# A change to a kernel

A Trainium2 kernel in raw Bass. Each change is traced through the code before it is run; then its result is given, and at the end why.

## The inputs

The reference program's inputs, by name, type and shape:

~~~text
x: float32 [4, 256, 128]
ctx_1024: float32 [4, 1601, 128]
L0_attn_Wq: float32 [128, 128]
L0_attn_Wk: float32 [128, 128]
L0_attn_Wv: float32 [128, 128]
L0_attn_Wb: float32 [4, 128]
L0_attn_conv_q: float32 [128, 4]
L0_attn_conv_k: float32 [128, 4]
L0_attn_conv_v: float32 [128, 4]
L0_attn_fir_s: float32 [4, 32, 3]
L0_attn_fir_m: float32 [4, 32, 15]
L0_attn_fir_l: float32 [4, 32, 63]
L0_attn_gate_w: float32 [4, 5, 128]
L0_attn_gate_b: float32 [4, 5]
L0_attn_log_temp: float32 [4, 1]
L0_attn_eps_param: float32 [4, 1]
L0_attn_norm_w: float32 [32]
L0_attn_Wo: float32 [128, 128]
L0_xattn_w_cq: float32 [128]
L0_xattn_b_cq: float32 []
L0_xattn_w_c: float32 [128]
L0_xattn_b_c: float32 []
L0_xattn_w_q: float32 [128]
L0_xattn_b_q: float32 []
L0_xattn_W_l: float32 [128, 512]
L0_xattn_b_l: float32 [128]
L0_ffn_gamma: float32 [128]
L0_ffn_beta: float32 [128]
L0_ffn_Wg: float32 [8, 128]
L0_ffn_bg: float32 [8]
L0_ffn_W1: float32 [8, 512, 128]
L0_ffn_b1: float32 [8, 512]
L0_ffn_W2: float32 [8, 128, 512]
L0_ffn_b2: float32 [8, 128]
L1_attn_w_qkv: float32 [128, 384]
L1_attn_b_qkv: float32 [384]
L1_attn_w_out: float32 [128, 128]
L1_attn_b_out: float32 [128]
L1_xattn_g_norm: float32 [128]
L1_xattn_null_kv: float32 [2, 64]
L1_xattn_Wq: float32 [128, 1024]
L1_xattn_Wkv: float32 [128, 2048]
L1_xattn_q_scale: float32 [64]
L1_xattn_k_scale: float32 [64]
L1_xattn_Wout: float32 [1024, 128]
L1_xattn_g_out: float32 [128]
L1_ffn_gate_w: float32 [128, 24]
L1_ffn_gate_b: float32 [24]
L1_ffn_w1: float32 [24, 128, 512]
L1_ffn_b1: float32 [24, 512]
L1_ffn_w2: float32 [24, 512, 128]
L1_ffn_b2: float32 [24, 128]
L2_attn_W_disp: float32 [128, 256]
L2_attn_W_val: float32 [128, 128]
L2_attn_rel_pos_emb: float32 [64, 16]
L2_attn_W_strain: float32 [16, 16]
L2_attn_W_pos: float32 [16, 16]
L2_attn_W_bond: float32 [16, 1]
L2_attn_W_dmg: float32 [16, 16]
L2_attn_b_dmg: float32 [16]
L2_attn_W_dmg_out: float32 [16, 1]
L2_attn_b_dmg_out: float32 [1]
L2_attn_W_cproj: float32 [128, 128]
L2_xattn_Wq: float32 [128, 128]
L2_xattn_bq: float32 [128]
L2_xattn_Wk: float32 [128, 128]
L2_xattn_bk: float32 [128]
L2_xattn_Wv: float32 [128, 128]
L2_xattn_bv: float32 [128]
L2_xattn_Wo: float32 [128, 128]
L2_xattn_bo: float32 [128]
L2_ffn_Wqkv: float32 [6, 128, 3072]
L2_ffn_q_scale: float32 [6, 64]
L2_ffn_k_scale: float32 [6, 64]
L2_ffn_Wo: float32 [6, 1024, 128]
L2_ffn_ln_g: float32 [6, 128]
L2_ffn_ln_b: float32 [6, 128]
L2_ffn_W1: float32 [6, 128, 682]
L2_ffn_b1: float32 [6, 682]
L2_ffn_W2: float32 [6, 341, 128]
L2_ffn_b2: float32 [6, 128]
L3_attn_Wr: float32 [128, 128]
L3_attn_Wk: float32 [128, 128]
L3_attn_Wv: float32 [128, 128]
L3_attn_Ww: float32 [128, 128]
L3_attn_Wo: float32 [128, 128]
L3_xattn_Wq1: float32 [16, 128, 8]
L3_xattn_bq1: float32 [16, 8]
L3_xattn_Wk1: float32 [16, 128, 8]
L3_xattn_bk1: float32 [16, 8]
L3_xattn_Wv1: float32 [16, 128, 8]
L3_xattn_bv1: float32 [16, 8]
L3_xattn_Wo1: float32 [128, 128]
L3_xattn_bo1: float32 [128]
L3_xattn_Wq2: float32 [16, 128, 8]
L3_xattn_bq2: float32 [16, 8]
L3_xattn_Wk2: float32 [16, 128, 8]
L3_xattn_bk2: float32 [16, 8]
L3_xattn_Wv2: float32 [16, 128, 8]
L3_xattn_bv2: float32 [16, 8]
L3_xattn_Wo2: float32 [128, 128]
L3_xattn_bo2: float32 [128]
L3_ffn_w_up: float32 [512, 128]
L3_ffn_w_down: float32 [128, 512]
~~~

## The kernel

This version passes the check below. Parts that the changes do not touch are left out, as marked.

~~~python
from contextlib import ExitStack
import numpy as np
import concourse.bass as bass
from concourse import mybir
F32 = mybir.dt.float32
U32 = mybir.dt.uint32
ALU = mybir.AluOpType
ACT = mybir.ActivationFunctionType
AX = mybir.AxisListType
P = 128
B = 4
T = 256
D = 128
NT = B * T // P
TB = T // P
S = 1601
BANK = 512
class Counter:
    def __init__(self, place, name, per=1, ahead=0):
        self.sem = place.semaphore(name)
        self.per, self.ahead = per, ahead
    def nth(self, n, it=0):
        return it * self.per + (n + self.ahead)
# ... lines 24 to 34 left out
    def sbuf(self, name, shape, dt=F32):
        return self.ctx.enter_context(self.nc.sbuf_tensor(f"{self.name}_{name}", shape, dt))
# ... lines 37 to 41 left out
    def counter(self, name, per=1, ahead=0):
        return Counter(self, name, per, ahead)
class Model:
    def __init__(self, nc, ctx, dram):
        place = Place(nc, ctx, "model")
        self.nc, self.dram, self.place = nc, dram, place
# ... lines 48 to 57 left out
    def sbuf(self, name, shape, dt=F32):
        return self.ctx.enter_context(self.m.nc.sbuf_tensor(f"{self.name}_{name}", shape, dt))
    def counter(self, name):
        return self.m.place.counter(f"{self.name}_{name}")
# ... lines 62 to 66 left out
        place = Place(nc, ctx, "load")
# ... lines 68 to 91 left out
def post_norm(m, early, last=False):
# ... lines 93 to 95 left out
    with ExitStack() as ctx:
        place = Place(nc, ctx, "norm")
# ... lines 98 to 100 left out
        shift = place.sbuf("shift", [P, NT])
# ... lines 102 to 180 left out
        place = Place(nc, ctx, "rows")
# ... lines 182 to 227 left out
CH = T // 32
# ... lines 229 to 251 left out
FIRS = ((0, 3), (1, 15), (5, 63))
FIR_SETS = 21
def delta_project(m, early, kT, kqT, vbT, gates, total):
    nc = m.nc
    H = 4
    Q, K, V, BETA = 0, 1, 2, 3
    with ExitStack() as ctx:
        place = Place(nc, ctx, "proj")
# ... lines 260 to 310 left out
        at = {V: ps[0][:, 0:2, :], K: ps[0][:, 2:4, :], Q: ps[1][:, 0:2, :], BETA: ps[1][:, 2:4, :]}
# ... lines 312 to 334 left out
        def _(pe):
# ... lines 336 to 355 left out
            def filtered(f, half, sets):
                first, taps = FIRS[f]
# ... lines 358 to 396 left out
        def _(act):
            act.activation(xpad[:, :, 3:], by_batch(m.XT[:, :]), ACT.Copy).then_inc(padded.sem, 1)
# ... lines 399 to 525 left out
def delta_inverse(m, kT, kqT, vbT, u, k, wT, attnT):
    nc = m.nc
    H = 4
    LEVELS = 5
    with ExitStack() as ctx:
        place = Place(nc, ctx, "tiles")
# ... lines 532 to 539 left out
        vb = place.sbuf("vb", [P, CH, P])
# ... lines 541 to 623 left out
        def _(act):
            for i, (to, v) in enumerate(((k, ps[0][:, 0:2, :]), (kb, ps[1][:, 0:2, :]), (vb, ps[1][:, 2:4, :]))):
                act.wait_ge(turned.sem, turned.nth(i + 1))
                act.activation(to[:, :, :].rearrange("p c x -> p (c x)"), v.rearrange("p k x -> p (k x)"), ACT.Copy).then_inc(rows_taken.sem, 1)
            for g in range(2):
                act.wait_ge(grams_made.sem, grams_made.nth(g + 1))
                act.activation(by32(raw, g), out_of(g, 0, P), ACT.Copy).then_inc(raw_ready.sem, 1)
            for s in range(1, LEVELS):
                for g in range(2):
                    act.wait_ge(M_made.sem, M_made.nth(2 * (s - 1) + g + 1))
                    act.activation(inv[:, 4 * g:4 * g + 4, :], ps[g][:, :, 2 * P:3 * P], ACT.Copy)
                    act.activation(by32(M1, g), out_of(g, 0, P), ACT.Copy).then_inc(M_ready.sem, 1)
# ... lines 636 to 664 left out
def delta_scan(m, kqT, k, u, wT, attnT, gates, total):
    nc = m.nc
    H = 4
    with ExitStack() as ctx:
        place = Place(nc, ctx, "scan")
# ... lines 670 to 746 left out
        def _(act):
            act.wait_ge(o_made.sem, o_made.nth(CH))
            act.activation(delta[:, :, :].rearrange("p (t c) d -> p c t d", c=4),
                           ps_w[:, :, 32:32 + 2 * P].rearrange("p c (t d) -> p c t d", d=P), ACT.Copy).then_inc(o_taken.sem, 1)
# ... lines 751 to 762 left out
        def _(dve):
# ... lines 764 to 776 left out
            later = delta[:, 1:, :].rearrange("p c (h d) -> p c h d", d=32)
# ... lines 778 to 797 left out
NORM_RANGE = float(2 ** 20)
# ... lines 799 to 805 left out
    for to, source in loads:
# ... lines 807 to 810 left out
def context_attention(m, early, QT, OT, neg_max, scale=1.0, choose=0, w=None, cols=None, out_bias=None, wq=None):
# ... lines 812 to 836 left out
    with ExitStack() as ctx:
        place = Place(nc, ctx, "context")
        keys, w_in, first_in = early.keys, early.w_in, early.first_in
        rows = place.sbuf("rows", [P, 2, KC, D + 1])
        KT = place.sbuf("KT", [P, 2, S]) if choose else keys
        probs = place.sbuf("probs", [P, 2, S])
        rest = place.sbuf("rest", [P, 2, S]) if choose else None
# ... lines 844 to 958 left out
        def _(act):
            act.wait_ge(w_in.sem, w_in.nth(16 * early.small))
            for e in plan:
# ... lines 962 to 965 left out
                elif kind == "k":
                    c0, c1 = PIECES[i]
                    act.activation(KT[:, n % 2, c0:c1], full(act, e)[:, 0:c1 - c0], ACT.Identity, bias=cols[:, 1:2]).then_inc(taken.sem, 1)
# ... lines 969 to 971 left out
                elif kind == "t":
                    slot = full(act, e)
                    lo, hi = GROUPS[i]
                    if hi < KC:
                        act.activation(PT[:, n % 2, lo:hi, :].rearrange("p c x -> p (c x)"), slot, ACT.Copy).then_inc(taken.sem, 1)
                    else:
                        act.activation(PT[0:LAST, n % 2, lo, :], slot[0:LAST, 0:P], ACT.Copy).then_inc(taken.sem, 1)
                elif kind == "v":
                    act.wait_ge(inv_ready.sem, inv_ready.nth(n + 1))
                    act.activation(O[:, n % 2, :], ps_o[:, 0:D], ACT.Copy, scale=inv[:, n:n + 1]).then_inc(o_taken.sem, 1)
                elif kind == "ot":
                    act.wait_ge(ot_made.sem, ot_made.nth(n + 1))
                    act.activation(OT[:, n * P:(n + 1) * P], ps_t[:, 0:P], ACT.Copy).then_inc(ot_taken.sem, 1)
# ... lines 985 to 987 left out
        def _(pool):
            pool.memset(rows[:, :, :, D:D + 1], 1.0).then_inc(ones_ready.sem, 1)
            if choose:
                for n in range(NT):
# ... lines 992 to 995 left out
                    pool.tensor_tensor(probs[:, n % 2, :], probs[:, n % 2, :], rest[:, n % 2, :], ALU.mult).then_inc(masked.sem, 1)
# ... lines 997 to 1040 left out
def bidaf(m, early):
    nc = m.nc
    with ExitStack() as outer:
# ... lines 1044 to 1049 left out
        with ExitStack() as ctx:
# ... lines 1051 to 1103 left out
            def _(act):
# ... lines 1105 to 1107 left out
                act.activation(m.Y[:, :, :], ps_y[:, :, :].rearrange("p h (t d) -> p (h t) d", d=D), ACT.Copy).then_inc(first_taken.sem, 1)
# ... lines 1109 to 1159 left out
    early.before = early.sbuf("before", [P, P])
    early.below = early.sbuf("below", [P, E, E])
    early.own = early.sbuf("own", [P, 1])
# ... lines 1163 to 1181 left out
def moe(m, early, name, E, normed):
    nc = m.nc
    F = 512
    FC = F // P
    HALVES = B * T // BANK
    PAIRS = 2 * B * T
# ... lines 1188 to 1195 left out
    with ExitStack() as ctx:
        place = Place(nc, ctx, "moe")
# ... lines 1198 to 1203 left out
        number, before, below, own, spare, home = early.number, early.before, early.below, early.own, early.spare, early.home
# ... lines 1205 to 1208 left out
        at = place.sbuf("at", [P, NT, 8], U32)
        atf = place.sbuf("atf", [P, NT, 8])
        gate = place.sbuf("gate", [P, NT, 2])
        first = place.sbuf("first", [P, NT, E])
# ... lines 1213 to 1215 left out
        slot = place.sbuf("slot", [P, NT, 2])
# ... lines 1217 to 1326 left out
        def _(dve):
# ... lines 1328 to 1375 left out
            dve.tensor_tensor(both[:, :, :], first[:, :, :], second[:, :, :], ALU.add).then_inc(both_ready.sem, 1)
# ... lines 1377 to 1414 left out
            dve.tensor_scalar(chosen[:, :], expert[:, :], own[:, 0:1], None, ALU.is_equal).then_inc(chosen_ready.sem, 1)
# ... lines 1416 to 1436 left out
            dve.tensor_tensor(first[:, :, :], first[:, :, :], second[:, :, :], ALU.add).then_inc(gates_ready.sem, 1)
# ... lines 1438 to 1491 left out
        def _(pe):
# ... lines 1493 to 1531 left out
            def up(t):
# ... lines 1533 to 1540 left out
            def down(t):
# ... lines 1542 to 1570 left out
def early_narrow(m, early, a):
    H, G, K = 4, 4, a.keys
# ... lines 1573 to 1576 left out
    early.wo = early.sbuf("wo", [P, D])
# ... lines 1578 to 1598 left out
def narrow_attention(m, early, a, qsrc, result=None, following=None):
    nc = m.nc
    H, DH, G = 4, 8, 4
    K = a.keys
# ... lines 1603 to 1609 left out
    if a.context:
        pieces = [(0, 512), (512, 1024), (1024, 1536)]
        rest = (1536, K)
# ... lines 1613 to 1629 left out
    def context_events():
# ... lines 1631 to 1639 left out
        def put(at, key, *e):
            later = [p for p in places if p >= at]
# ... lines 1642 to 1692 left out
    with ExitStack() as ctx:
        place = Place(nc, ctx, "narrow")
        qk, cols, wv, wo, rows = early.qk, early.cols, early.wv, early.wo, early.rows
# ... lines 1696 to 1765 left out
        def _(sp):
# ... lines 1767 to 1769 left out
            if following is not None:
# ... lines 1771 to 1773 left out
                for h in range(H):
                    for k in range(2):
                        sp.dma_start(following.KQ[32 * h + DH:32 * h + DH + 1, k, :, 0:S], m.dram["c_ones"]).then_inc(following.ones_in.sem, 16)
            if a.context:
                for b in range(B):
# ... lines 1779 to 1782 left out
                    for g in range(G):
                        for h in range(H):
                            at = DH * (H * g + h)
                            sp.dma_start(KQ[32 * h:32 * h + DH, b % 2, g, :], close[at:at + DH, :]).then_inc(KQ_in[b % 2].sem, 16)
# ... lines 1787 to 1914 left out
        def _(act):
# ... lines 1916 to 1918 left out
            for e in plan:
# ... lines 1920 to 1948 left out
                elif kind == "take":
# ... lines 1950 to 1952 left out
                    act.activation(OTx[:, :], ps_o[:, 0:T], ACT.Copy).then_inc(pv_taken.sem, 1)
# ... lines 1954 to 2043 left out
    early.wo = early.sbuf("wo", [P, 8, D])
    early.null = early.sbuf("null", [P, 2, 256])
    early.gains = early.sbuf("gains", [P, 2])
# ... lines 2047 to 2062 left out
        place = Place(nc, ctx, "cosine")
# ... lines 2064 to 2067 left out
def wide_attention(m, early, xnT):
    nc = m.nc
    K = S + 1
# ... lines 2071 to 2132 left out
    with ExitStack() as ctx:
        place = Place(nc, ctx, "wide")
        wq, wk, wv, wo = early.wq, early.wk, early.wv, early.wo
        null, gains, source = early.null, early.gains, early.source
# ... lines 2137 to 2162 left out
        taken_act = place.counter("taken_act")
# ... lines 2164 to 2173 left out
        def wait_taken(engine, e):
            engine.wait_ge(taken_by(e).sem, taken_by(e).nth(side_rank[e]))
        def wait_made(engine, e):
            i = rank[e] % RING
            engine.wait_ge(made[i].sem, made[i].nth(rank[e] // RING + 1))
# ... lines 2179 to 2209 left out
        def _(pe):
            pe.wait_ge(cleared.sem, cleared.nth(2))
            pe.wait_ge(w_in.sem, w_in.nth(16 * 6))
            for e in plan:
                kind, n, i = e
                if kind in ("s1", "s2"):
                    s, pair, tile = n // 4, n % 4 // 2, n % 2
                    if n % 4 == 0 and kind == "s1":
                        wait_taken(pe, ("kt", s, KU - 1))
                        wait_taken(pe, ("qt", s, 0))
# ... lines 2220 to 2301 left out
        def _(act):
            act.preload_act_table_set("natural_log_exp_and_others")
            act.wait_ge(cleared.sem, cleared.nth(2))
            for e in plan:
                kind, n, i = e
                if kind in ("k", "q"):
# ... lines 2308 to 2310 left out
                    act.activation(raw[0:rows, u, 0:wide], bank[0:rows, 0:wide], ACT.Copy).then_inc(taken.sem, 1)
                elif kind == "v" and not by_dve(e):
# ... lines 2313 to 2316 left out
                    act.activation(V[0:rows, n % 2, 2 * i:2 * i + many, :], bank[0:rows, 0:wide].rearrange("p (c v) -> p c v", v=256), ACT.Copy)\
                       .then_inc(taken.sem, 1)
                elif kind == "kt":
# ... lines 2320 to 2322 left out
                    act.activation(KQ[:, n % 2, :, 2 * i * P:2 * i * P + wide],
                                   bank[:, 0:2 * many * P].rearrange("p (a c) -> p a c", a=2)[:, :, 0:wide], ACT.Copy).then_inc(taken.sem, 1)
                elif kind == "root":
# ... lines 2326 to 2344 left out
                elif kind == "turn" and not by_dve(e):
                    to, src, taken = take_turn(act, e)
                    act.activation(to, src, ACT.Copy).then_inc(taken.sem, 1)
                elif kind == "take":
# ... lines 2349 to 2351 left out
                    act.activation(OT[:, n // 4 % 2, n % 4, :], bank[:, 0:P], ACT.Copy).then_inc(taken.sem, 1)
# ... lines 2353 to 2382 left out
        def _(dve):
            dve.wait_ge(w_in.sem, w_in.nth(16 * 6))
            dve.tensor_scalar(gains[:, 0:1], gains[:, 0:1], gains[:, 1:2], 8.0 * NORM_RANGE, ALU.mult, ALU.mult)
            dve.drain().then_inc(cleared.sem, 1)
            dve.wait_ge(cleared.sem, cleared.nth(2))
            for e in plan:
                kind, n, i = e
                if kind == "sum":
# ... lines 2391 to 2398 left out
                elif kind == "root":
# ... lines 2400 to 2408 left out
                elif kind == "qt":
                    bank, taken = full(dve, e)
                    dve.tensor_scalar(KQ[:, n % 2, :, K:], bank[:, :].rearrange("p (a c) -> p a c", a=2), gains[:, 0:1], None, ALU.mult)\
# ... lines 2412 to 2444 left out
                elif kind == "wo":
# ... lines 2446 to 2455 left out
        place = Place(nc, ctx, "rows")
# ... lines 2457 to 2489 left out
def normed_columns(m, early, xnT):
    nc = m.nc
    with ExitStack() as ctx:
        place = Place(nc, ctx, "normed")
# ... lines 2494 to 2505 left out
        def _(dve):
# ... lines 2507 to 2520 left out
            for half in range(2):
                dve.wait_ge(turned.sem, turned.nth(half + 1))
                cols = slice(half * BANK, (half + 1) * BANK)
# ... lines 2524 to 2549 left out
def peridynamic(m, early):
    nc = m.nc
    J = 64
    H = 16
    E = 16
    G = 2
# ... lines 2556 to 2574 left out
def peridynamic_project(m, early, moved, value, pos, mask, b_out):
    nc = m.nc
    G, J, PAD = 2, 64, 63
    with ExitStack() as ctx:
        place = Place(nc, ctx, "project")
# ... lines 2580 to 2595 left out
        def _(pe):
            pe.wait_ge(w_in.sem, w_in.nth(16 * 6))
            for n, (what, i, half) in enumerate(jobs):
                cols = slice(half * BANK, (half + 1) * BANK)
# ... lines 2600 to 2613 left out
        def _(dve):
            dve.memset(moved[:, :, :, :, 0:PAD], 0.0)
            dve.memset(value[:, :, 0:PAD], 0.0)
            for n, (what, i, half) in enumerate(jobs):
                dve.wait_ge(product_ready.sem, product_ready.nth(n + 1))
                cols = slice(half * BANK, (half + 1) * BANK)
                batches = slice(2 * half, 2 * half + 2)
# ... lines 2621 to 2630 left out
def peridynamic_bonds(m, moved, pos, b_dmg, logits, damage):
    nc = m.nc
    G, J, PAD, JB = 2, 64, 63, 16
# ... lines 2634 to 2645 left out
    def first(jb):
# ... lines 2647 to 2650 left out
    rank = [sum(by_pool(k) == by_pool(i) for k in range(i + 1)) for i in range(NU)]
    with ExitStack() as ctx:
        place = Place(nc, ctx, "bonds")
# ... lines 2654 to 2669 left out
        def sides(i):
            g, jb, p, c = units[i]
            j, t0 = jb * JB + 4 * c + p, first(jb)
# ... lines 2673 to 2704 left out
        def _(act):
            act.preload_act_table(ACT.Gelu)
            act.wait_ge(cleared.sem, cleared.nth(1))
            for kind, i in plan:
                if kind == "unit":
                    g, jb, p, c = units[i]
                    j, t0 = jb * JB + 4 * c + p, first(jb)
# ... lines 2712 to 2718 left out
                elif kind == "take":
                    g, jb = blocks[i]
                    t0 = first(jb)
# ... lines 2722 to 2724 left out
                    for k in range(2):
                        for half in range(2):
                            ins = act.activation(rows[:, k, 2 * half:2 * half + 2, t0:T],
                                                 ps[:, k, half, 0:2 * (T - t0)].rearrange("p (b t) -> p b t", b=2), ACT.Copy)
                    ins.then_inc(rows_taken.sem, 1)
        @block.tensor
        def _(pe):
            pe.wait_ge(out4_in.sem, out4_in.nth(16))
            for kind, i in plan:
                if kind == "unit":
                    g, jb, p, c = units[i]
                    t0 = first(jb)
# ... lines 2737 to 2753 left out
def peridynamic_gather(m, mask, b_out, weights, damage, value):
    nc = m.nc
    J, H, JB = 64, 16, 8
# ... lines 2757 to 2760 left out
    with ExitStack() as ctx:
        place = Place(nc, ctx, "gather")
# ... lines 2763 to 2796 left out
        def first(jb):
# ... lines 2798 to 2816 left out
        def _(pe):
# ... lines 2818 to 2837 left out
            def spread_out(n):
# ... lines 2839 to 2845 left out
                t0 = first(jb)
                for r in range(2):
                    row = slice(64 * q + 32 * r, 64 * q + 32 * r + 32)
# ... lines 2849 to 2852 left out
            def add(n):
# ... lines 2854 to 2857 left out
                t0 = first(jb)
                for s in range(2):
                    c = 2 * (n % 2) + s
                    for r in range(4):
                        row = slice(32 * r, 32 * r + 32)
# ... lines 2863 to 2896 left out
        def _(act):
# ... lines 2898 to 2901 left out
            def take(n, t, k):
                act.wait_ge(w_turned.sem, w_turned.nth(n + 1))
                act.activation(turn_of(k, t), ps_w[:, n % 4, :].rearrange("p (b t) -> p b t", b=4), ACT.Copy)\
                   .then_inc(wT_act.sem, 1)
            for t in range(HALF):
                act.wait_ge(shifted_dve.sem, shifted_dve.nth(t + 1))
                act.activation(weights[:, t, :, :], weights[:, t, :, :], ACT.Exp).then_inc(exp_ready.sem, 1)
                act.activation(damage[:, HALF + t, :, :], damage[:, HALF + t, :, :], ACT.Copy, scale=-10.0).then_inc(scaled.sem, 1)
# ... lines 2910 to 2918 left out
            for half in range(2):
# ... lines 2920 to 2922 left out
                for r in range(4):
                    ins = act.activation(sums[:, r, :], ps_o[:, r, :], ACT.Copy)
# ... lines 2925 to 2950 left out
        def _(dve):
            def shift(t):
# ... lines 2953 to 2971 left out
            shift(0)
            shift(1)
            for t in range(HALF - 2):
                invert(t)
                shift(t + 2)
# ... lines 2977 to 2981 left out
            for n, (half, jb, o, q) in enumerate(units):
# ... lines 2983 to 2989 left out
                t0 = first(jb)
# ... lines 2991 to 3017 left out
        place = Place(m.nc, ctx, "topk")
# ... lines 3019 to 3022 left out
WIN = 32
def early_local(m, early):
    DH, FC = 64, 3
    FP = FC * P
    early.factors = early.sbuf("factors", [P, TB, 4, DH])
    early.mask = early.sbuf("mask", [P, TB, DH])
    early.wqkv = early.sbuf("wqkv", [P, 2, 3072])
    early.wo = early.sbuf("wo", [P, 2, 8, D])
    early.gains = early.sbuf("gains", [P, 2, 4, DH])
    early.up = early.sbuf("up", [P, 2, 2 * FP + 2 * FC + 3])
    early.down = early.sbuf("down", [P, 2, FC, D])
    early.tables_in = early.counter("tables_in")
    early.qkv_in = [early.counter(f"qkv_in{i}") for i in range(2)]
    early.gains_in = [early.counter(f"gains_in{i}") for i in range(2)]
    early.out_in = [early.counter(f"out_in{i}") for i in range(2)]
    early.gate_in = [early.counter(f"gate_in{i}") for i in range(2)]
    early.load(early.qkv_in[0], early.wqkv[:, 0, :], m.dram["L2_ffn_qkv"][0, :, :])
    early.load(early.tables_in, early.factors[:, :, :, :], m.dram["c_factors"])
    early.load(early.gains_in[0], early.gains[:, 0, :, :], m.dram["L2_ffn_gains"][0:1, :, :].broadcast_to([P, 4, DH]))
    early.load(early.tables_in, early.mask[:, :, :], m.dram["L2_ffn_mask"])
    early.load(early.out_in[0], early.wo[:, 0, :, :], m.dram["L2_ffn_out"][0, :, :, :])
    early.load(early.gate_in[0], early.up[:, 0, :], m.dram["L2_ffn_up"][0, :, :])
    early.load(early.gate_in[0], early.down[:, 0, :, :], m.dram["L2_ffn_down"][0, :, :, :])
def local_transformer(m, early):
    with ExitStack() as ctx:
        place = Place(m.nc, ctx, "layers")
# ... lines 3049 to 3051 left out
def local_layers(m, early, Z):
    nc = m.nc
    LAYERS = 6
    H, DH, PAIRS = 16, 64, 8
    SLOTS = 4
    ROUNDS = LAYERS * NT
    GROUPS = LAYERS * B
    FC = 3
    FP = FC * P
    BIAS = 2 * FP
# ... lines 3062 to 3075 stand in the diff
    OF_GROUP = ("xs", "gm", "ga", "gb", "gv", "gx", "gd", "sh")
    def exists(e):
        kind, n = e
        if kind == "table":
            return n < LAYERS
        if kind == "xs":
            return 0 <= n < GROUPS - B
# ... lines 3083 to 3089 stand in the diff
    def last_round(g):
        return 2 * g + 1
    with ExitStack() as ctx:
        place = Place(nc, ctx, "local")
        xs = place.sbuf("xs", [P, B, WIN + T])
        KT = place.sbuf("KT", [P, 8, 2, WIN + T])
        factors, mask, wqkv, wo, gains, up, down = early.factors, early.mask, early.wqkv, early.wo, early.gains, early.up, early.down
        tables_in, qkv_in, gains_in, out_in, gate_in = early.tables_in, early.qkv_in, early.gains_in, early.out_in, early.gate_in
        eps = place.sbuf("eps", [P, 1])
        table = place.sbuf("table", [P, 2, TB, 4, DH])
        sq = place.sbuf("sq", [P, 2, H, DH])
        turn1 = place.sbuf("turn1", [P, 2, 2, H, DH])
# ... lines 3102 to 3108 stand in the diff
        inv = place.sbuf("inv", [P, 2, PAIRS, 2])
        PT = place.sbuf("PT", [P, PAIRS, P])
        O = place.sbuf("O", [P, PAIRS, 2, DH])
        OT = place.sbuf("OT", [P, PAIRS, P])
        shifted = place.sbuf("shifted", [P, T])
        centred = place.sbuf("centred", [P, T])
# ... lines 3115 to 3123 left out
        taken_act = place.counter("taken_act")
# ... lines 3125 to 3129 left out
        rotated = place.counter("rotated")
        masked_ready = place.counter("masked_ready")
        lowered = place.counter("lowered")
        probs_ready = place.counter("probs_ready")
        shifted_ready = place.counter("shifted_ready")
        squares_ready = place.counter("squares_ready")
# ... lines 3136 to 3141 stand in the diff
            engine.wait_ge(made[r % SLOTS].sem, made[r % SLOTS].nth(r // SLOTS + 1))
        def full(engine, e):
            wait_made(engine, e)
            return ps[rank[e] % SLOTS]
        def wait_taken(engine, e):
            side = taken_dve if e[0] in BY_DVE else taken_act
            engine.wait_ge(side.sem, side.nth(side_rank[e]))
        def empty(pe, e):
            r = rank[e]
            if r >= SLOTS:
                wait_taken(pe, units[r - SLOTS])
            return ps[r % SLOTS], made[r % SLOTS]
        def wait_layer(engine, arrived, l, many=1):
            engine.wait_ge(arrived[l % 2].sem, arrived[l % 2].nth(16 * many * (l // 2 + 1)))
        def of_heads(v):
            return v.rearrange("p i c -> p (i c)").rearrange("p (h d) -> p h d", d=DH)
        def tokens(g):
# ... lines 3159 to 3179 stand in the diff
            for e in plan:
                kind, n = e
                if e not in rank:
                    continue
                l, b, u = n // NT, n % NT // TB, n % TB
                if kind in OF_GROUP:
                    l, b = n // B, n % B
                i = l % 2
                if kind == "q":
                    if n % NT == 0:
                        wait_layer(pe, qkv_in, l)
                    if u == 0:
                        pe.wait_ge(xs_ready.sem, xs_ready.nth(2 if l == 0 else 2 + 2 * ((l - 1) * B + b + 1)))
                elif kind in ("qt", "kt"):
                    pe.wait_ge(rotated.sem, rotated.nth(2 * n + 1 + (kind == "qt")))
                elif kind == "s":
                    wait_taken(pe, ("qt", n))
# ... lines 3197 to 3203 stand in the diff
                elif kind == "wo":
                    if n % NT == 0:
                        wait_layer(pe, out_in, l)
                    wait_taken(pe, ("ot", n))
                elif kind == "gm":
                    pe.wait_ge(shifted_ready.sem, shifted_ready.nth(2 * n + 2))
                elif kind == "gv":
                    pe.wait_ge(squares_ready.sem, squares_ready.nth(n + 1))
                elif kind == "ga":
                    if b == 0:
                        wait_layer(pe, gate_in, l, 2)
                    pe.wait_ge(xn_ready.sem, xn_ready.nth(n + 1))
                elif kind == "gd":
                    wait_taken(pe, ("gb", n))
                slot, ready = empty(pe, e)
                if kind in ("q", "k"):
                    at = (kind == "k") * H * DH
# ... lines 3221 to 3232 stand in the diff
                    v = v.rearrange("p h d -> p (h d)") if kind in ("qt", "kt") else v.rearrange("p a h d -> p (a h d)")
                    for p in range(PAIRS):
                        mm = pe.transpose(slot[:, p // 4, (p % 4) * P:(p % 4 + 1) * P], v[:, p * P:(p + 1) * P], m.ident[:, :])
                elif kind in ("s", "o"):
                    for p in range(PAIRS):
                        for j in range(4):
                            w = 4 * u + j
# ... lines 3240 to 3246 stand in the diff
                    for p in range(PAIRS):
                        mm = pe.matmul(slot[:, 0, 0:P], wo[:, i, p, :], OT[:, p, :], start=(p == 0), stop=(p == PAIRS - 1))
                elif kind == "gm":
                    mm = pe.matmul(slot[:, 0, 0:T], m.ones[:, :], shifted[:, :], start=True, stop=True)
                elif kind == "gv":
                    mm = pe.matmul(slot[:, 0, 0:T], m.ones[:, :], squares[:, :], start=True, stop=True)
                elif kind in ("ga", "gb"):
                    for j, f in enumerate((0, 1) if kind == "ga" else (2,)):
                        for side in range(2):
                            mm = pe.matmul(slot[:, side, j * T:(j + 1) * T], up[:, i, side * FP + f * P:side * FP + (f + 1) * P], centred[:, :],
                                           start=True, stop=True, skip_group_check=True)
                elif kind == "gd":
                    for f in range(FC):
                        mm = pe.matmul(slot[:, 0, 0:T], down[:, i, f, :], h[:, f, :], start=(f == 0), stop=(f == FC - 1))
                mm.then_inc(ready.sem, 1)
        @block.scalar
        def _(act):
            act.preload_act_table_set("natural_log_exp_and_others")
            act.activation(xs[0:D // 2, :, WIN:], m.XT[0:D // 2, :].rearrange("p (b t) -> p b t", t=T), ACT.Copy).then_inc(xs_ready.sem, 1)
            act.wait_ge(cleared.sem, cleared.nth(1))
            for e in plan:
# ... lines 3268 to 3277 left out
                elif kind == "root":
                    if ("ga", (n - 6) // 2) in rank and n % 2 == 0:
# ... lines 3280 to 3284 left out
                elif kind in ("qt", "pt", "ot"):
                    slot = full(act, e)
                    to = {"qt": QT, "pt": PT, "ot": OT}[kind]
                    if n >= 1:
                        wait_made(act, ({"qt": "s", "pt": "o", "ot": "wo"}[kind], n - 1))
                    act.activation(to[:, :, :].rearrange("p a c -> p (a c)"), slot[:, :, :].rearrange("p i c -> p (i c)"), ACT.Copy)\
                       .then_inc(taken_act.sem, 1)
                elif kind == "kt":
                    slot = full(act, e)
                    if u == 0 and n >= 2 * TB:
                        wait_made(act, ("s", n - TB - 1))
# ... lines 3296 to 3307 stand in the diff
                       .then_inc(probs_ready.sem, 1)
                elif kind == "sh":
                    wait_taken(act, ("wo", last_round(n)))
                    act.activation(shifted[0:D // 2, :], Z[0:D // 2, tokens(n)], ACT.Copy).then_inc(shifted_ready.sem, 1)
                elif kind == "gv":
                    slot = full(act, e)
                    act.activation(rstd[:, :], slot[:, 0, 0:T], ACT.Ln, bias=eps[:, 0:1], scale=1.0 / D).then_inc(taken_act.sem, 1)
                    act.drain()
                    act.activation(rstd[:, :], rstd[:, :], ACT.Exp, scale=-0.5).then_inc(rstd_ready.sem, 1)
                elif kind in ("ga", "gb"):
                    if kind == "ga" and b == 0:
                        wait_layer(act, gate_in, l, 2)
                    slot = full(act, e)
                    for j, f in enumerate((0, 1) if kind == "ga" else (2,)):
                        a = act.activation(gate[:, f, :], slot[:, 1, j * T:(j + 1) * T], ACT.Gelu, bias=up[:, i, BIAS + FC + f:BIAS + FC + f + 1])
                    a.then_inc(gelu_ready.sem, 1)
                elif kind == "xs":
                    wait_taken(act, ("gd", n))
                    act.activation(xs[0:D // 2, b, WIN:], Z[0:D // 2, tokens(n)], ACT.Copy).then_inc(xs_ready.sem, 1)
        @block.gpsimd
        def _(pool):
# ... lines 3329 to 3334 stand in the diff
                if kind in ("q", "k"):
                    j = int(kind == "k")
                    wait_taken(pool, e)
                    pool.tensor_tensor(turn1[:, n % 2, j, :, :], turn1[:, n % 2, j, :, :], turn2[:, j, :, :], ALU.add)
                    if j:
                        pool.drain().then_inc(added.sem, 1)
                elif kind in ("root", "rest"):
                    j = int(kind == "root")
# ... lines 3343 to 3345 left out
                    by = ss[:, n % 2, j, :].rearrange("p (h o) -> p h o", o=1).broadcast_to([P, H, DH])
                    pool.tensor_tensor(v, v, by, ALU.mult).then_inc(rotated.sem, 1)
                elif kind == "s":
                    pool.wait_ge(masked_ready.sem, masked_ready.nth(n + 1))
                    v = masked[:, n % 2, :, :, :].rearrange("p h a d -> p (h a) d")
                    over = top[:, n % 2, :, :].rearrange("p h (a o) -> p (h a) o", o=1).broadcast_to([P, H, DH])
# ... lines 3352 to 3356 left out
        def _(dve):
            def make_table(l):
                wait_layer(dve, gains_in, l)
                dve.tensor_tensor(table[:, l % 2, :, :, :], factors[:, :, :, :],
                                  gains[:, l % 2, :, :].rearrange("p (o c) d -> p o c d", o=1).broadcast_to([P, TB, 4, DH]), ALU.mult)\
                   .then_inc(table_ready.sem, 1)
            dve.memset(xs[D // 2:, :, WIN:WIN + 1], 0.0)
            dve.memset(shifted[D // 2:, 0:1], 0.0)
            dve.wait_ge(cleared.sem, cleared.nth(1))
            dve.tensor_copy(xs[D // 2:, :, WIN + 1:], m.XT[D // 2:, :].rearrange("p (b t) -> p b t", t=T)[:, :, 0:T - 1]).then_inc(xs_ready.sem, 1)
# ... lines 3367 to 3370 left out
            for e in plan:
# ... lines 3372 to 3378 left out
                elif kind in ("q", "k"):
# ... lines 3380 to 3387 left out
                    dve.tensor_tensor(turn1[:, n % 2, j, :, :], v, factor(0, 0, DH), ALU.mult)
                    dve.tensor_tensor(turn2[:, j, :, 0:32], v[:, :, 32:], factor(1, 0, 32), ALU.mult)
                    dve.tensor_tensor(turn2[:, j, :, 32:], v[:, :, 0:32], factor(1, 32, 64), ALU.mult).then_inc(taken_dve.sem, 1)
                elif kind == "sum":
# ... lines 3392 to 3395 left out
                elif kind == "s":
                    slot = full(dve, e)
                    both = masked[:, n % 2, :, :, :].rearrange("p h a d -> p (h a) d")
                    dve.tensor_tensor(both, of_heads(slot[:, :, :]),
                                      mask[:, u, :].rearrange("p (o d) -> p o d", o=1).broadcast_to([P, H, DH]), ALU.add)\
# ... lines 3401 to 3403 left out
                elif kind == "exp":
# ... lines 3405 to 3410 left out
                elif kind == "o":
                    slot = full(dve, e)
                    if n >= 1:
                        wait_made(dve, ("ot", n - 1))
                    dve.tensor_tensor(O[:, :, :, :].rearrange("p a h d -> p h a d"),
                                      slot[:, :, :].rearrange("p h (a d) -> p h a d", d=DH),
                                      inv[:, n % 2, :, :].rearrange("p a (h o) -> p h a o", o=1).broadcast_to([P, 2, PAIRS, DH]), ALU.mult)\
                       .then_inc(taken_dve.sem, 1)
                elif kind == "wo":
# ... lines 3420 to 3429 left out
                elif kind == "gx":
                    if b == 0:
                        wait_layer(dve, gate_in, l, 2)
                    dve.wait_ge(rstd_ready.sem, rstd_ready.nth(n + 1))
                    dve.scalar_tensor_tensor(out=centred[:, :], in0=centred[:, :], scalar=up[:, i, NORM:NORM + 1], in1=rstd[:, :], op0=ALU.mult, op1=ALU.mult)
                    dve.drain()
                    dve.tensor_scalar(centred[:, :], centred[:, :], up[:, i, NORM + 1:NORM + 2], None, ALU.add).then_inc(xn_ready.sem, 1)
                elif kind in ("ga", "gb"):
                    dve.wait_ge(gelu_ready.sem, gelu_ready.nth(2 * n + 1 + (kind == "gb")))
                    slot = ps[rank[e] % SLOTS]
                    for j, f in enumerate((0, 1) if kind == "ga" else (2,)):
                        a = dve.scalar_tensor_tensor(out=h[:, f, :], in0=slot[:, 0, j * T:(j + 1) * T], scalar=up[:, i, BIAS + f:BIAS + f + 1],
                                                     in1=gate[:, f, :], op0=ALU.add, op1=ALU.mult)
                    a.then_inc(taken_dve.sem, 1)
                elif kind == "gd":
# ... lines 3445 to 3447 left out
                    dve.scalar_tensor_tensor(out=to, in0=slot[:, 0, 0:T], scalar=up[:, i, NORM + 2:NORM + 3], in1=to, op0=ALU.add, op1=ALU.add)\
                       .then_inc(taken_dve.sem, 1)
                elif kind == "xs":
                    dve.drain()
                    dve.tensor_copy(xs[D // 2:, b, WIN + 1:], Z[D // 2:, n % B * T:(n % B + 1) * T - 1]).then_inc(xs_ready.sem, 1)
# ... lines 3453 to 3460 left out
def linear_recurrence(m, early):
    nc = m.nc
    HALVES = B * T // BANK
    with ExitStack() as ctx:
        place = Place(nc, ctx, "recur")
# ... lines 3466 to 3486 left out
        def _(pe):
            pe.wait_ge(w_in.sem, w_in.nth(16 * (len(RECUR) + 1)))
            for n in range(4 * HALVES):
                i, half = n // HALVES, n % HALVES
                cols = slice(half * BANK, (half + 1) * BANK)
# ... lines 3492 to 3495 left out
            for half in range(HALVES):
                cols = slice(half * BANK, (half + 1) * BANK)
# ... lines 3498 to 3501 left out
            for t in range(NT):
                tok = slice(t * P, (t + 1) * P)
# ... lines 3504 to 3507 left out
        def _(act):
            for n in range(4 * HALVES):
                i, half = n // HALVES, n % HALVES
                cols = slice(half * BANK, (half + 1) * BANK)
                act.wait_ge(product_ready.sem, product_ready.nth(n + 1))
                act.activation([kT, vT, dT, rT][i][:, cols], ps[:, n % 2, :], ACT.Sigmoid if i >= 2 else ACT.Copy)\
# ... lines 3514 to 3517 left out
        def _(dve):
            dve.wait_ge(product_taken.sem, product_taken.nth(4 * HALVES))
            dve.tensor_scalar(dT[:, :], dT[:, :], 0.99, None, ALU.mult)
            for half in range(HALVES):
                cols = slice(half * BANK, (half + 1) * BANK)
# ... lines 3523 to 3525 left out
            for b in range(B):
                tok = slice(b * T, (b + 1) * T)
# ... lines 3528 to 3552 left out
def early_ternary(m, early):
    FC = 4
# ... lines 3555 to 3558 left out
def ternary_ffn(m, early):
    nc = m.nc
    F = 512
    FC = F // P
    with ExitStack() as ctx:
        place = Place(nc, ctx, "ternary")
# ... lines 3565 to 3597 left out
        def _(dve):
# ... lines 3599 to 3628 left out
            for n in range(2 * FC):
                half, f = n // FC, n % FC
                cols = slice(half * BANK, (half + 1) * BANK)
# ... lines 3632 to 3654 left out
        def _(pe):
# ... lines 3656 to 3671 left out
            for t in range(NT):
                tok = slice(t * P, (t + 1) * P)
# ... lines 3674 to 3695 left out
def narrow_layout(wq, wk, wv, wo, bq, bk, bv, bo, close=False):
# ... lines 3697 to 3706 left out
    return {"qk": np.concatenate([side(wq), side(wk)], axis=2), "v": wv, "o": wo.reshape(D, D),
# ... lines 3708 to 3711 left out
def attention_inputs(x):
# ... lines 3713 to 3731 left out
    put("L1_xattn", q=x["L1_xattn_Wq"].reshape(D, 4, 256), k=kv[:, 0:1024].reshape(D, 4, 256), v=kv[:, 1024:].reshape(D, 4, 256), null=null,
        out=x["L1_xattn_Wout"].reshape(8, P, D).transpose(1, 0, 2),
        gains=np.stack([np.tile(x["L1_xattn_q_scale"], 2), np.tile(x["L1_xattn_k_scale"], 2)], axis=1))
# ... lines 3735 to 3747 left out
    made["L2_ffn_qkv"] = and_first(np.concatenate([w[:, :, 0:2048], by_parity], axis=2))
    made["L2_ffn_out"] = and_first(x["L2_ffn_Wo"].reshape(6, 8, P, D).transpose(0, 2, 1, 3))
    gains = [a for k in "qk" for g in [x[f"L2_ffn_{k}_scale"]] for a in (g, np.roll(g, 32, axis=1))]
    made["L2_ffn_gains"] = and_first(np.stack(gains, axis=1))
# ... lines 3752 to 3759 left out
    made["L2_ffn_up"] = np.concatenate(sides + columns, axis=2)
    made["L2_ffn_down"] = pad(x["L2_ffn_W2"], 1).reshape(6, 3, P, D).transpose(0, 2, 1, 3)
# ... lines 3762 to 3792 left out
def expert_inputs(x):
    made = {}
    for name, w1, w2 in [("L0_ffn", "W1", "W2"), ("L1_ffn", "w1", "w2")]:
        up = x[f"{name}_{w1}"]
        down = x[f"{name}_{w2}"]
        down = down.reshape(down.shape[0], -1, P, D).transpose(0, 2, 1, 3).reshape(down.shape[0], P, -1)
        made[f"{name}_w12"] = np.concatenate([up, down], axis=2)
# ... lines 3800 to 3803 left out
def constants():
    i = np.arange(P)
    half = np.arange(0, 64, 2, dtype=np.float32)
# ... lines 3807 to 3812 left out
    up = NORM_RANGE ** 0.5
    factors = np.stack([8 * up * cos * scale, 8 * up * sin * scale, up * cos / scale, up * sin / scale], axis=1)
    r, c = i[:, None] % 32, np.arange(32)[None, :]
    lower = [(r // (2 * s) == c // (2 * s)) & (r // s % 2 == 1) & (c // s % 2 == 0) for s in (1, 2, 4, 8, 16)]
    first = (r % 2 == 0) & (c == r + 1)
    levels = np.stack([-1.0 * a for a in [first] + lower[1:]] + [1.0 * (r <= c)], axis=1)
# ... lines 3819 to 3850 left out
def kernel(**inputs):
    import concourse.bacc as bacc
    from concourse.bass_utils import run_bass_kernel_spmd
# ... lines 3854 to 3863 left out
    arrays, dram = {}, {}
# ... lines 3865 to 3867 left out
        dram[name] = nc.dram_tensor(f"in_{name}", a.shape, mybir.dt.from_np(a.dtype), kind="ExternalInput").ap()
# ... lines 3869 to 3872 left out
~~~

## The check

Each version is built for the chip and then run in the instruction-level simulator with its race detector on. The run must end, and the outputs must be finite and agree with the reference within bounds. A version can fail by a data race, a semaphore race, a deadlock, NaN or inf, wrong values, a read of memory that it has not written, or a refusal by the build. The simulator fills memory that was never written with NaN and refuses most reads of bytes that still belong to an earlier tile.

## Change 1, to the kernel above

~~~diff
--- before.py
+++ after.py
@@ -3062,14 +3062,14 @@
     NORM = BIAS + 2 * FC
     def rounds():
         for r in range(ROUNDS + 7):
-            yield from [("q", r), ("kt", r - 1), ("exp", r - 2), ("va", r)]
+            yield from [("q", r), ("kt", r - 1), ("exp", r - 2)]
             if r % 2:
                 shift, last = (r - 5) // 2, (r - 7) // 2
                 yield from [("gm", shift), ("k", r), ("pt", r - 2), ("gd", last), ("qt", r - 1), ("sum", r), ("ot", r - 3), ("xs", last),
-                            ("root", r), ("vb", r), ("gv", shift), ("s", r - 1), ("rest", r), ("wo", r - 3), ("o", r - 2), ("gx", shift)]
+                            ("root", r), ("v", r), ("gv", shift), ("s", r - 1), ("rest", r), ("wo", r - 3), ("o", r - 2), ("gx", shift)]
             else:
                 g = (r - 6) // 2
-                yield from [("k", r), ("pt", r - 2), ("ga", g), ("gb", g), ("qt", r - 1), ("sum", r), ("ot", r - 3), ("root", r), ("vb", r),
+                yield from [("k", r), ("pt", r - 2), ("ga", g), ("gb", g), ("qt", r - 1), ("sum", r), ("ot", r - 3), ("root", r), ("v", r),
                             ("s", r - 1), ("rest", r), ("wo", r - 3), ("o", r - 2), ("sh", (r - 4) // 2)]
             if r % NT == 4:
                 yield ("table", r // NT + 1)
@@ -3083,7 +3083,7 @@
         return 0 <= n < (GROUPS if kind in OF_GROUP else ROUNDS)
     plan = [e for e in rounds() if exists(e)]
     BY_DVE = ("q", "k", "o", "s", "wo", "gm", "ga", "gb", "gd")
-    BY_ACT = ("pt", "qt", "kt", "va", "vb", "ot", "gv")
+    BY_ACT = ("pt", "qt", "kt", "v", "ot", "gv")
     units = [e for e in plan if e[0] in BY_DVE + BY_ACT]
     rank = {e: i for i, e in enumerate(units)}
     side_rank = {e: sum((f[0] in BY_DVE) == (e[0] in BY_DVE) for f in units[:i + 1]) for i, e in enumerate(units)}
@@ -3102,7 +3102,7 @@
         turn2 = place.sbuf("turn2", [P, 2, H, DH])
         ss = place.sbuf("ss", [P, 2, 2, H])
         QT = place.sbuf("QT", [P, PAIRS, P])
-        V2 = place.sbuf("V2", [P, 3, 4, BANK])
+        V2 = place.sbuf("V2", [P, 3, 2, 2, BANK])
         masked = place.sbuf("masked", [P, 2, 2, PAIRS, DH])
         top = place.sbuf("top", [P, 2, 2, PAIRS])
         probs = place.sbuf("probs", [P, 2, PAIRS, 2, DH])
@@ -3136,6 +3136,8 @@
         rstd_ready = place.counter("rstd_ready")
         xn_ready = place.counter("xn_ready")
         gelu_ready = place.counter("gelu_ready")
+        V_own = place.counter("V_own", per=16 * 2)
+        V_prev = [place.counter(f"V_prev{k}", per=16 * (2, 4)[k]) for k in range(2)]
         block = ctx.enter_context(nc.Block())
         def wait_made(engine, e):
             r = rank[e]
@@ -3159,21 +3161,40 @@
             return slice(g % B * T, (g % B + 1) * T)
         @block.sync
         def _(sp):
-            for l in range(1, LAYERS):
-                i = l % 2
+            def project_weights(l):
                 if l >= 2:
-                    wait_made(sp, ("vb", (l - 1) * NT - 1))
-                sp.dma_start(wqkv[:, i, :], m.dram["L2_ffn_qkv"][l, :, :]).then_inc(qkv_in[i].sem, 16)
+                    wait_made(sp, ("v", (l - 1) * NT - 1))
+                sp.dma_start(wqkv[:, l % 2, :], m.dram["L2_ffn_qkv"][l, :, :]).then_inc(qkv_in[l % 2].sem, 16)
                 if l >= 2:
                     sp.wait_ge(table_ready.sem, table_ready.nth(l - 1))
-                sp.dma_start(gains[:, i, :, :], m.dram["L2_ffn_gains"][l:l + 1, :, :].broadcast_to([P, 4, DH])).then_inc(gains_in[i].sem, 16)
+                sp.dma_start(gains[:, l % 2, :, :], m.dram["L2_ffn_gains"][l:l + 1, :, :].broadcast_to([P, 4, DH])).then_inc(gains_in[l % 2].sem, 16)
+            def out_weights(l):
                 if l >= 2:
                     wait_made(sp, ("wo", (l - 1) * NT - 1))
-                sp.dma_start(wo[:, i, :, :], m.dram["L2_ffn_out"][l, :, :, :]).then_inc(out_in[i].sem, 16)
+                sp.dma_start(wo[:, l % 2, :, :], m.dram["L2_ffn_out"][l, :, :, :]).then_inc(out_in[l % 2].sem, 16)
+            def gate_weights(l):
                 if l >= 2:
                     wait_taken(sp, ("gd", (l - 1) * B - 1))
-                sp.dma_start(up[:, i, :], m.dram["L2_ffn_up"][l, :, :]).then_inc(gate_in[i].sem, 16)
-                sp.dma_start(down[:, i, :, :], m.dram["L2_ffn_down"][l, :, :, :]).then_inc(gate_in[i].sem, 16)
+                sp.dma_start(up[:, l % 2, :], m.dram["L2_ffn_up"][l, :, :]).then_inc(gate_in[l % 2].sem, 16)
+                sp.dma_start(down[:, l % 2, :, :], m.dram["L2_ffn_down"][l, :, :, :]).then_inc(gate_in[l % 2].sem, 16)
+            project_weights(1)
+            out_weights(1)
+            gate_weights(1)
+            for n in range(ROUNDS):
+                l, u, k = n // NT, n % TB, n % 3
+                wait_taken(sp, ("v", n))
+                for hp in range(2):
+                    first, later = slice(64 * hp, 64 * hp + 32), slice(64 * hp + 32, 64 * hp + 64)
+                    sp.dma_start(V2[later, k, :, 0, :], V2[first, k, :, 1, :]).then_inc(V_own.sem, 16)
+                    sp.dma_start(V2[first, k, 1, 0, :], V2[later, k, 0, 1, :]).then_inc(V_prev[u].sem, 16)
+                    if u:
+                        sp.dma_start(V2[first, k, 0, 0, :], V2[later, (n - 1) % 3, 1, 1, :]).then_inc(V_prev[u].sem, 16)
+                if l >= 1 and l + 1 < LAYERS and n % NT == 3:
+                    out_weights(l + 1)
+                if l >= 1 and l + 1 < LAYERS and n % NT == 6:
+                    gate_weights(l + 1)
+                if n % NT == NT - 1 and 2 <= l + 2 < LAYERS:
+                    project_weights(l + 2)
         @block.tensor
         def _(pe):
             pe.wait_ge(cleared.sem, cleared.nth(1))
@@ -3197,7 +3218,9 @@
                 elif kind == "pt":
                     pe.wait_ge(probs_ready.sem, probs_ready.nth(n + 1))
                 elif kind == "o":
-                    wait_taken(pe, ("vb", n))
+                    pe.wait_ge(V_own.sem, V_own.nth(0, n + 1))
+                    pe.wait_ge(V_prev[u].sem, V_prev[u].nth(0, n // 2 + 1))
+                    wait_taken(pe, ("v", n))
                     wait_taken(pe, ("pt", n))
                 elif kind == "ot":
                     wait_taken(pe, ("o", n))
@@ -3221,12 +3244,12 @@
                     for j in range(2):
                         mm = pe.matmul(slot[:, j, :], xs[:, b, WIN + u * P:WIN + (u + 1) * P], wqkv[:, i, at + j * BANK:at + (j + 1) * BANK],
                                        start=True, stop=True)
-                elif kind in ("va", "vb"):
+                elif kind == "v":
                     for j in range(2):
-                        w = 4 * u + 2 * (kind == "vb") + j
+                        own = WIN + u * P + 64 * j
                         for hp in range(2):
                             at = 2 * H * DH + hp * BANK
-                            mm = pe.matmul(slot[64 * hp:64 * hp + 64, j, :], xs[:, b, WIN * w:WIN * w + 64], wqkv[:, i, at:at + BANK],
+                            mm = pe.matmul(slot[64 * hp:64 * hp + 64, j, :], xs[:, b, own:own + 64], wqkv[:, i, at:at + BANK],
                                            start=True, stop=True, skip_group_check=True)
                 elif kind in ("qt", "kt", "pt", "ot"):
                     v = {"qt": turn1[:, n % 2, 0], "kt": turn1[:, n % 2, 1], "pt": probs[:, n % 2], "ot": O[:, :, :, :]}[kind]
@@ -3240,7 +3263,7 @@
                             for hp in range(2):
                                 half = slice(64 * hp, 64 * hp + 64)
                                 left = QT if kind == "s" else PT
-                                right = KT[half, p, b % 2, WIN * w:WIN * w + 64] if kind == "s" else V2[half, n % 3, j, 64 * p:64 * p + 64]
+                                right = KT[half, p, b % 2, WIN * w:WIN * w + 64] if kind == "s" else V2[half, n % 3, j // 2, j % 2, 64 * p:64 * p + 64]
                                 mm = pe.matmul(slot[32 * j:32 * j + 32, hp, 64 * p:64 * p + 64], left[half, p, 32 * j:32 * j + 32],
                                                right, start=True, stop=True, skip_group_check=True)
                 elif kind == "wo":
@@ -3296,12 +3319,13 @@
                     act.activation(KT[:, :, b % 2, WIN + u * P:WIN + (u + 1) * P],
                                    slot[:, :, :].rearrange("p i c -> p (i c)").rearrange("p (a c) -> p a c", c=P), ACT.Copy)\
                        .then_inc(taken_act.sem, 1)
-                elif kind in ("va", "vb"):
+                elif kind == "v":
                     slot = full(act, e)
-                    j = 2 * (kind == "vb")
-                    if n >= 3 and kind == "va":
+                    if n >= 3:
                         wait_made(act, ("o", n - 3))
-                    act.activation(V2[:, n % 3, j:j + 2, :], slot[:, :, :], ACT.Copy).then_inc(taken_act.sem, 1)
+                        if (n - 2) % TB:
+                            act.wait_ge(V_prev[1].sem, V_prev[1].nth(0, (n - 2) // 2 + 1))
+                    act.activation(V2[:, n % 3, :, 1, :], slot[:, :, :], ACT.Copy).then_inc(taken_act.sem, 1)
                 elif kind == "exp":
                     act.wait_ge(lowered.sem, lowered.nth(n + 1))
                     act.activation(probs[:, n % 2, :, :, :].rearrange("p a h d -> p h a d"), masked[:, n % 2, :, :, :], ACT.Exp)\
@@ -3329,6 +3353,7 @@
             pool.memset(xs[:, :, 0:WIN], 0.0)
             pool.memset(eps[:, :], 1e-5)
             pool.memset(KT[:, :, :, 0:WIN], 0.0)
+            pool.memset(V2[:, :, 0, 0, :], 0.0)
             pool.drain().then_inc(cleared.sem, 1)
             for e in plan:
                 kind, n = e
~~~

### Trace

1. Hunks in order.
- Plan: `va` and `vb` become one `v` per round, after `root`; `BY_ACT` follows.
- `V2` goes from `[P, 3, 4, BANK]` to `[P, 3, 2, 2, BANK]`.
- New counters: `V_own` (per 32), and `V_prev[0]` (per 32), `V_prev[1]` (per 64).
- SP: weight loads are split into three functions and interleaved with SBUF to SBUF copies of `V2`.
- PE `o` waits on `V_own`, `V_prev[u]` and `v`; PE `v` projects 64 own tokens per `j`; `o` reads `V2[half, n % 3, j // 2, j % 2, ...]`.
- ACT `v` evacuates to `V2[:, n % 3, :, 1, :]` and waits on `V_prev[1]`. Pool clears `V2[:, :, 0, 0, :]`.

2. Layout: do the copies build the 64 keys of each window? PE takes `xs` columns `WIN + u*P + 64*j`, so `V2[half, k, a, 1]` holds window 2a in its first 32 partitions and 2a+1 in the later 32. That is the key set of odd window 2a+1. For even window 2a, `V2[later, k, :, 0] <- V2[first, k, :, 1]` supplies window 2a. `V2[first, k, 1, 0] <- V2[later, k, 0, 1]` supplies window 1 for window 2. For u=1, `V2[later, (n-1)%3, 1, 1]` supplies window 3 of the previous tile. The placement is right.

3. Is the padding of window 0 sound when u=0? Slot 0 is used by n=0 (u=0), n=3 (u=1) and n=6 (u=0). At n=6, `V2[first, 0, 0, 0]` still holds the rows copied for n=3, where the old code had V=0. `mask[:, u, :]` varies with u, and beyond causality only the padding differs between tiles, which points to masked padding with probability zero. The stale rows are finite, so they contribute 0. The mask's values are in lines left out. For n=0 and n=2 the bytes are zero from the Pool memset, finished by `pool.drain().then_inc(cleared.sem, 1)`, which PE and ACT await before any V write.

4. Sizes and legality. Per partition, 3·4·512 and 3·2·2·512 elements are equal, so no space is added. Each matmul writes 64 partitions by 512 fp32, one bank, at partition 0 or 64. The copies step partitions only in dim 0 and stay in SBUF, so SP may issue them. Source and destination have matching shapes `[32, 2, 512]` or `[32, 512]`.

5. Ring of four PSUM slots. An even round's units are q, kt, k, pt, ga, gb, qt, ot, v, s, wo, o. `v` waits for `ga` taken, `s` for `gb`, `wo` for `qt`, `o` for `ot`. In an odd round `gv` waits for `gd`, `s` for `qt`, `o` for `v`. Each points back in the plan and DVE or ACT reaches that unit earlier in the same plan. ACT `v(n)` waits for `o(n-3)`, made in the previous round. No cycle arises.

6. SP stalls. `out_weights(2)` is issued at n=11 and waits for `wo` 7, made in round 10. `gate_weights(2)` at n=14 waits for `gd` 3, in round 13. `project_weights(2)` at n=7 waits for `v` 7, already made. The last calls are `project_weights(5)` at n=31, `out_weights(5)` at n=35 and `gate_weights(5)` at n=38. Every layer 1 to 5 is loaded once, and each wait is met by work that needs no later copy. This hunk does not deadlock.

7. Reuse of a `V2` slot. ACT `v(n)` overwrites slot n%3. The slot's cross read by tile n-2 happens when n-2 is odd, and `V_prev[1].nth(0, (n - 2) // 2 + 1)` covers it: for n=3 it waits 64, four copies of tile 1. `V_prev[1]` copies of tile 3 cannot be issued before that ACT wait, so this count is exact. The other reads and writes of tile n-3 rest on `wait_made(act, ("o", n - 3))`, hence on PE's waits in `o`.

8. Counts. Tile n adds 2·16 = 32 to `V_own`; PE waits `nth(0, n + 1)` = 32(n+1). `V_prev[0]` gains 32 per even tile and `V_prev[1]` 64 per odd tile, matching `n // 2 + 1`. At n=47 the waits are 1536 and 1536. Totals agree.

9. Do PE's totals identify whose copies landed? For o(0), PE waits `V_own` >= 32. In program order PE has already issued v(1) in round 1 and v(2) in round 2, since o(0) comes at the end of round 2. ACT v(1) and v(2) have n < 3 and no wait for o or for copies. SP only does `wait_taken(sp, ("v", n))` before each batch; it never waits for the previous batch's completion. So six `V_own` copies, from tiles 0, 1 and 2, may be in flight, up to 96 in increments, while PE waits for 32.

10. Does one queue order them? The Trainium skill's DMA page says completion is not FIFO per issuing engine, and that two DMAs in flight sharing one semaphore let an early engine of the later DMA fill the earlier count. Thus 32 can be made of tile 0's part and tile 1's part. Nothing orders tile 1's increments after the wait for 32. Other waits in `o`, `V_prev[0]` >= 32 and `v(0)` taken, do not count tile 0's own copies: `wait_taken` is only ACT's evacuation.

11. A middle trip, n=10. ACT `v(12)` waits for o(9), so `V_own` has reached at least 320 by count. Copies of tiles 10, 11 and 12 can overlap while PE waits 352. The same mixing recurs on every tile until the last. `V_prev[0]` has it too: o(10) waits 192, and tile 12's copies may be issued with no completion of tile 10's before them. For odd n, ACT's wait in step 7 stops it. At n=47 no later copies exist.

12. Consequence. The data read of `V2[later, 0, :, 0, :]` by o(0) is also not truly ordered with its copy, but the first fault is the ambiguous wait. The weight loads use `qkv_in[l % 2]` with consumers in between, so they do not share it.

13. Weighing: layout, counts, ring and weight loads close. What stays open is `V_own`, met by increments of tiles n, n+1 and n+2, and `V_prev[0]` likewise. The forecast is a semaphore race at the wait in o(0), a data race on `V2` being its second face. If completions in the simulator were treated as ordered per queue, the version would probably pass.

Verdict before the run: it fails with a semaphore race (chance of passing: 27 in 100).

### Result

The version failed with a semaphore race.

~~~text
SemaphoreRace: PE (I-26720) waits for semaphore $155 local33_V_own >= 32, which can be met by SP (I-26177) (incremented it to 16), SP (I-26179) (incremented it to 32) and also by SP (I-26182) (incremented it to 48), SP (I-26185) (incremented it to 64): on hardware the wait may pass after either.
~~~

## Trying a fix

Steps 9 to 11 name the fault: PE I-26720 waits for `local33_V_own >= 32`, counting tile 0's SP I-26177 and I-26179, while tile 1's I-26182 and I-26185 may already raise it to 64. Step 11 finds `V_prev[0]` alike. Each slot of `V2` needs its own counter.

~~~diff
--- before.py
+++ after.py
@@ -3137,6 +3137,6 @@
         xn_ready = place.counter("xn_ready")
         gelu_ready = place.counter("gelu_ready")
-        V_own = place.counter("V_own", per=16 * 2)
-        V_prev = [place.counter(f"V_prev{k}", per=16 * (2, 4)[k]) for k in range(2)]
+        V_own = [place.counter(f"V_own{k}", per=16 * 4) for k in range(3)]
+        V_prev = place.counter("V_prev", per=16 * 2)
         block = ctx.enter_context(nc.Block())
         def wait_made(engine, e):
@@ -3186,8 +3186,8 @@
                 for hp in range(2):
                     first, later = slice(64 * hp, 64 * hp + 32), slice(64 * hp + 32, 64 * hp + 64)
-                    sp.dma_start(V2[later, k, :, 0, :], V2[first, k, :, 1, :]).then_inc(V_own.sem, 16)
-                    sp.dma_start(V2[first, k, 1, 0, :], V2[later, k, 0, 1, :]).then_inc(V_prev[u].sem, 16)
+                    sp.dma_start(V2[later, k, :, 0, :], V2[first, k, :, 1, :]).then_inc(V_own[k].sem, 16)
+                    sp.dma_start(V2[first, k, 1, 0, :], V2[later, k, 0, 1, :]).then_inc(V_own[k].sem, 16)
                     if u:
-                        sp.dma_start(V2[first, k, 0, 0, :], V2[later, (n - 1) % 3, 1, 1, :]).then_inc(V_prev[u].sem, 16)
+                        sp.dma_start(V2[first, k, 0, 0, :], V2[later, (n - 1) % 3, 1, 1, :]).then_inc(V_prev.sem, 16)
                 if l >= 1 and l + 1 < LAYERS and n % NT == 3:
                     out_weights(l + 1)
@@ -3219,6 +3219,7 @@
                     pe.wait_ge(probs_ready.sem, probs_ready.nth(n + 1))
                 elif kind == "o":
-                    pe.wait_ge(V_own.sem, V_own.nth(0, n + 1))
-                    pe.wait_ge(V_prev[u].sem, V_prev[u].nth(0, n // 2 + 1))
+                    pe.wait_ge(V_own[n % 3].sem, V_own[n % 3].nth(0, n // 3 + 1))
+                    if u:
+                        pe.wait_ge(V_prev.sem, V_prev.nth(0, n // 2 + 1))
                     wait_taken(pe, ("v", n))
                     wait_taken(pe, ("pt", n))
@@ -3325,5 +3326,5 @@
                         wait_made(act, ("o", n - 3))
                         if (n - 2) % TB:
-                            act.wait_ge(V_prev[1].sem, V_prev[1].nth(0, (n - 2) // 2 + 1))
+                            act.wait_ge(V_prev.sem, V_prev.nth(0, (n - 2) // 2 + 1))
                     act.activation(V2[:, n % 3, :, 1, :], slot[:, :, :], ACT.Copy).then_inc(taken_act.sem, 1)
                 elif kind == "exp":
~~~

Four copies per tile give 64 on its slot's counter; the slot's next copies follow ACT's wait for `o(n - 3)`, hence PE's wait. `V_prev` gains 32 per odd tile, and ACT awaits these before the next odd tile's copies. Even tiles read bytes that PE's earlier waits already cover. Risks are one more semaphore than before in net terms being two, and the stale padding of step 3, whose mask values are not printed. A pass is likely. Chance of passing: 85 in 100.

The patched version passed the check.

The run confirms that the mended counts and the kept layout pass; the patched version was not run on a chip. The patch cures the fault and keeps the copies in flight together, so nothing of the change is given up. The forecast's semaphore total is muddled: three semaphores become four, a net gain of one. For tiles 0 and 2 the even-tile padding is Pool's zeros, awaited through `cleared`. No run tested dropping PE's even-tile `V_prev` wait alone.

## Why change 1 failed

The deciding rule is stated by the Trainium skill's DMA page: a DMA's engines finish independently, so two DMAs in flight on one semaphore can fill each other's count. A later increment is harmless if it is ordered after the wait, or after the increments that the wait counted. Before the change ACT alone wrote these `V2` rows, and `wait_taken(pe, ("vb", n))` covered its writes. By the skill page a chip could be harmed: PE could read `V2` rows whose copy has not landed (not run).

The trace in hindsight. The forecast was right, and steps 9 and 10 decided it. The recounts hold: 96 for three tiles, 352 and 192 for o(10), and 1536 for both totals at n = 47. Step 9's inclusion of tile 2 follows from the code, but the message names only tile 1. Step 11's same doubt on `V_prev[0]` is sound and was not run to a report; the patched version removes that counter. Step 3 leaned on the left-out mask values. The patched version keeps that layout and the zeroing, and its pass settles the layout for the simulator's check, as it does steps 5 and 6.

To carry over. Where DMAs fill rotating buffers, check whether a later slot's copies can be issued before the consumer's wait on the earlier slot is met. If they share one semaphore, its cumulative count does not identify the landed copies, unless something else orders the later copies after the counted ones.
